# A change to a kernel

A Trainium2 kernel in raw Bass. Each change is traced through the code before it is run; then its result is given, and at the end why.

## The inputs

From the reference program:

~~~python
kernel_name = 'mk_adaln_d1_jaxref_r2_6effe8'
~~~

The reference program's inputs, by name, type and shape:

~~~text
L0_attn_x: float32 [4, 2048, 512]
L0_attn_W_qkv: float32 [512, 1536]
L0_attn_b_qkv: float32 [1536]
L0_attn_W_proj: float32 [512, 512]
L0_attn_b_proj: float32 [512]
L0_ffn_attn_mask: bool [2048, 2048]
L0_ffn_Wg: float32 [512, 16]
L0_ffn_Wq: float32 [16, 512, 64]
L0_ffn_bq: float32 [16, 64]
L0_ffn_Wkv: float32 [16, 512, 128]
L0_ffn_bkv: float32 [16, 128]
L0_ffn_Wo: float32 [16, 64, 512]
L0_ffn_bo: float32 [512]
L0_ffn_ln_g: float32 [512]
L0_ffn_ln_b: float32 [512]
L0_c: float32 [4, 512]
L0_wmod: float32 [512, 3072]
~~~

## The kernel

This version passes the check below. Parts that the changes do not touch are left out, as marked.

~~~python
from contextlib import ExitStack
import concourse.bass as bass
from concourse import mybir
ALU = mybir.AluOpType
ACT = mybir.ActivationFunctionType
AX = mybir.AxisListType
F32 = mybir.dt.float32
F16 = mybir.dt.float16
BF16 = mybir.dt.bfloat16
P = 128
EPS = 1e-5
W_SCALE = 64.0
M_SCALE = 256.0
MASKED = -1e30
def wait_value(count):
    return max(count, 0) if isinstance(count, int) else count
def adaln_block_kernel(nc, x, w_qkv, b_qkv, w_proj, b_proj, ln_g, ln_b, c, w_mod, rope_cos, rope_sin, out):
    B, T, C = x.shape
    N_QKV = w_qkv.shape[1]
    HS = 32
    H = C // HS
    HG = P // HS
    NG = H // HG
    KC = C // P
    NT = T // P
    QC = 512
    TPC = QC // P
    NC_ = T // QC
    GW = HG * 3 * HS
    R = 3 * HS
    RM = R + 2
    SCALE = float(HS) ** -0.5
    STEPS = [(cq, kt) for cq in range(NC_) for kt in range(TPC * (cq + 1))]
    UNITS = [(qt, kc) for qt in range(NT) for kc in range(qt // TPC + 1)]
    NS = len(STEPS)
    assert len(UNITS) == NS
    PAIRS = [s for s, (cq, kt) in enumerate(STEPS) if kt < TPC * cq and kt % 2 == 0]
    NP = len(PAIRS)
    LEAVE = {cq: max(i for i, (q, _) in enumerate(STEPS) if q == cq) + 1 for cq in range(NC_ - 1)}
    LEAVE[NC_ - 1] = -1
    def leaving(s, stage):
        return next((cq for cq, at in LEAVE.items() if at + stage == s), None)
    T0 = (NT - NT // 3 - 1) // 2
    HEAD_AT = {6 + 2 * k: k for k in range(NT)}
# ... lines 45 to 50 stand in the diff
    def tail_at(g, first, last):
        if first:
            return {}
# ... lines 54 to 62 left out
    RING = NG * NS * HG + 2 * NT
    ot_d = nc.dram_tensor("attn_out_T", (B, P, NG, 2, T), F16, kind="Internal").ap()
    mod_d = nc.dram_tensor("modulation", (B, 8, C), F32, kind="Internal").ap()
    w16_d = nc.dram_tensor("w_qkv_halves", (P, 2, KC, N_QKV), F16, kind="Internal").ap()
    with ExitStack() as ctx:
        def sb(name, shape, dt):
            return ctx.enter_context(nc.sbuf_tensor(name, shape, dt))
        def sem(name):
            return ctx.enter_context(nc.semaphore(name))
        hT = sb("hT", [P, 2, KC, T], F16)
        wg = sb("wg", [P, 2, 2, KC, GW], F16)
        wp16 = sb("wp16", [P, 2, KC, C], F16)
        qk = sb("qk", [P, 2, 2, HG, T], F16)
        v32 = sb("v32", [P, 2, NT, HG * HS], F32)
        prob = sb("prob", [P, 3, 2, 2, QC], F32)
        psum2 = sb("psum2", [P, 2, 2, QC], F32)
        bc = sb("bc", [P, 6, C], F32)
# ... lines 80 to 82 left out
        xs = sb("xs", [P, 2, C], F32)
        wk = sb("wk", [P, 2, C], F32)
        x1 = sb("x1", [P, 2, C], F32)
        otin = sb("otin", [P, 2, NG, 2, 2 * P], F16)
# ... lines 87 to 91 left out
        osum = sb("osum", [P, QC], F32)
        dsum = sb("dsum", [P, QC], F32)
        ot16 = sb("ot16", [P, 2, QC], F16)
# ... lines 95 to 98 left out
        ident = sb("ident", [P, P], F32)
# ... lines 100 to 106 left out
        colmod = sb("colmod", [P, 2, KC], F32)
        stats = sb("stats", [P, 2, 6], F32)
        mv = sb("mv", [P, 2, 2], F32)
        mv2 = sb("mv2", [P, 2, 2], F32)
        rstd = sb("rstd", [P, 2, 1], F32)
        rstd2 = sb("rstd2", [P, 2, 1], F32)
# ... lines 113 to 116 left out
        stage_wqkv = stage_w[:, 0:KC * N_QKV].rearrange("p (k n) -> p k n", k=KC)
        stage_wproj = stage_w[:, KC * N_QKV:KC * (N_QKV + C)].rearrange("p (k n) -> p k n", k=KC)
        stage_wmod = qk[:].rearrange("p a b h t -> p (a b h t)").bitcast(F32)[:, 0:KC * 6 * C].rearrange(
            "p (k n) -> p k n", k=KC)
        stage_w16 = prob[:].rearrange("p a b h q -> p (a b h q)").bitcast(F16).rearrange(
            "p (a k n) -> p a k n", a=2, k=KC)
# ... lines 123 to 140 stand in the diff
        head_stat, head_rstd, head_norm, head_hi, head_done = (
            sem(n) for n in ("head_stat", "head_rstd", "head_norm", "head_hi", "head_done"))
        qkv_mm, qkv_evac, rope_a, rope_r, hi2, split, qk_tr, tr_evac = (
            sem(n) for n in ("qkv_mm", "qkv_evac", "rope_a", "rope_r", "hi2", "split", "qk_tr", "tr_evac"))
        ring_full, ring_free = sem("ring_full"), sem("ring_free")
        m_split, m_tr, m_cp, m_dma = (sem(n) for n in ("m_split", "m_tr", "m_cp", "m_dma"))
# ... lines 147 to 160 stand in the diff
        def batches(eng, body):
            body(0, first=True, last=False)
            with eng.Fori(1, B - 1) as b:
                body(b, first=False, last=False)
            return body(B - 1, first=False, last=True)
# ... lines 166 to 174 stand in the diff
                        sp.dma_start(colmod[:, i, :], mod_d[b, i, :].rearrange("(k p) -> p k", p=P)).then_inc(col_ld, 16)
            def load_group(g):
                sp.dma_start(wg[:, g % 2].rearrange("p a k n -> p (a k) n"), w16_d[:, :, :, g * GW:(g + 1) * GW].rearrange(
                    "p a k n -> p (a k) n")).then_inc(wg_ld[g % 2], 16)
                sp.dma_start(bg[:, g % 2, :], b_qkv[g * GW:(g + 1) * GW].rearrange("(a n) -> a n", a=1).to_broadcast(
                    [P, GW])).then_inc(wg_ld[g % 2], 16)
# ... lines 181 to 189 stand in the diff
                sp.dma_start(prow[:, i, :], row.rearrange("(a n) -> a n", a=1).to_broadcast([B, C])).then_inc(row_ld, 16)
            sp.dma_start(cos_sb[:], rope_cos.rearrange("(t p) n -> p t n", p=P)).then_inc(misc_ld, 16)
            sp.dma_start(sin_sb[:], rope_sin.rearrange("(t p) n -> p t n", p=P)).then_inc(misc_ld, 16)
# ... lines 193 to 207 stand in the diff
                    sp.dma_start(qk[R + i:R + i + 1, par, 0, :, :].rearrange("p h (t q) -> p (h t) q", q=P),
                                 mrow[i * HG * NT:(i + 1) * HG * NT, :]).then_inc(m_dma, 16)
            def tail_loads(b, t, xs_use, count):
# ... lines 211 to 217 stand in the diff
                    cq = t // TPC
                    sp.wait_ge(ot_dma, 16 * (NG * NC_ * (b + 1) - NC_ + cq + 1))
# ... lines 220 to 233 stand in the diff
                    if not (last and g >= NG - 2):
                        sp.wait_ge(qkv_evac, NT * (NG * b + g + 1))
                        load_group((g + 2) % NG)
                    tail, head, own = tail_at(g, first, last), head_at(g, last), own_at(g, last)
                    for s in range(NS):
# ... lines 239 to 243 left out
                        if s + 2 in tail:
                            t = tail[s + 2]
                            Z = NT * (b - 1) + t
# ... lines 247 to 258 left out
                        if s + 5 in head:
                            t = head[s + 5]
                            if t >= 2 or first:
                                sp.wait_ge(head_norm, NT * (b + 1) + t - 1)
                            elif t == 0:
                                sp.wait_ge(tail_e, NT * (b - 1) + 2 * T0)
# ... lines 265 to 279 stand in the diff
        def _(pool):
            pool.memset(ident[:], 0.0)
# ... lines 282 to 313 left out
            def head_low(b, t):
                pool.wait_ge(head_hi, NT * b + t + 1)
                pool.tensor_tensor(hT[:, 1, :, t * P:(t + 1) * P], x1[:, t % 2, :].rearrange("p (k q) -> p k q", k=KC),
                                   hT[:, 0, :, t * P:(t + 1) * P], ALU.subtract).then_inc(head_done, 1)
            def add_pair(G, j):
                s = PAIRS[j]
                for p in range(2):
                    pool.wait_ge(exp_done, HG * (NS * G + s + 1) + 2 * p + 2)
                    pool.wait_ge(pair_used, wait_value(NP * G + j))
                    pool.tensor_tensor(psum2[:, p], prob[:, s % 3, p], prob[:, (s + 1) % 3, p],
                                       ALU.add).then_inc(pair_sum, 1)
            def out_norm(G, cq):
                pool.wait_ge(o_rcp, TPC * (NC_ * G + cq + 1))
                pool.tensor_tensor(osum[:], osum[:], dsum[:], ALU.mult).then_inc(o_norm, 1)
            def out_low(G, cq):
                pool.wait_ge(o_hi, NC_ * G + cq + 1)
                pool.tensor_tensor(ot16[:, 1, :], osum[:], ot16[:, 0, :],
                                   ALU.subtract).then_inc(ot_split, 1)
# ... lines 332 to 339 stand in the diff
                if stage == 0:
                    tail_x(b, t, job)
                    pool.drain()
                    pool.wait_ge(ring_free, use + 1)
                    pool.wait_ge(out_dma[i], 16 * (NT // 2 * b + t // 2))
# ... lines 345 to 367 stand in the diff
                inv_std(rstd2[:, t % 2, :], mv2[:, t % 2, :]).then_inc(tail_r2, 1)
            for t in range(NT + 1):
# ... lines 370 to 377 left out
            def body(b, first, last):
# ... lines 379 to 381 left out
                for g in range(NG):
                    G = NG * b + g
                    nxt = not (last and g == NG - 1)
# ... lines 385 to 390 left out
                    for s in range(NS):
                        if nxt:
                            n += N_UNITS[s]
                        if s in tail:
                            uses[tail[s]] = ring_base(b) + n
# ... lines 396 to 402 stand in the diff
                                tail_stage(b - 1, t, stage, uses[t], job)
                        if s in own:
                            tail_x(b, own[s], jobs + NT // 2 + own[s] // 2)
# ... lines 406 to 414 left out
                        for stage, out_stage in ((2, out_norm), (4, out_low)):
                            cq = leaving(s, stage)
# ... lines 417 to 433 stand in the diff
                act.wait_ge(qk_tr, wait_value(N - 2))
                act.copy(qk16[:, t % 3, :, HS:2 * HS], ropeR[:, t % 3, :, 0, :])
                act.copy(qk16[:, t % 3, :, R + 2 * HS:R + 3 * HS], ropeR[:, t % 3, :, 1, :]).then_inc(hi2, 1)
            def transposed(G, par, t):
                act.wait_ge(qk_tr, NT * G + t + 1)
# ... lines 439 to 445 stand in the diff
                        transposed(G, par, t - 3)
            def maxima(G):
                act.wait_ge(m_tr, G + 1)
# ... lines 449 to 455 stand in the diff
                    maxima(G)
                    if not (last and g == NG - 1):
                        qkv(G + 1, (g + 1) % 2)
                    for s, (cq, kt) in enumerate(STEPS):
                        w = QC - P * max(kt - TPC * cq, 0)
                        S = NS * G + s
                        for h in range(HG):
                            p = h // 2
                            act.wait_ge(st_mm, HG * S + h + 1)
                            act.wait_ge(pv_done, wait_value(S - 2 if s >= 3 else NS * G))
                            if s < 3:
                                act.wait_ge(pair_sum, wait_value(2 * NP * G))
                            elif s - 3 in PAIRS or s - 4 in PAIRS:
                                j = PAIRS.index(s - 3 if s - 3 in PAIRS else s - 4)
# ... lines 470 to 477 stand in the diff
                        out = leaving(s, 3)
                        if out is not None and not (out == NC_ - 1 and g == 0 and first):
                            out_high(G - (out == NC_ - 1), out)
                    leave(G, NC_ - 1)
            def leave(G, cq):
                last_step = NS * G + max(i for i, (q, _) in enumerate(STEPS) if q == cq)
                act.wait_ge(pv_done, last_step + 1)
                act.wait_ge(ot_split, wait_value(NC_ * G + cq))
                act.copy(dsum[:], ps_d[:])
                act.copy(osum[:], ps_o[:]).then_inc(o_free, 1)
            def out_high(G, cq):
                act.wait_ge(o_norm, NC_ * G + cq + 1)
# ... lines 490 to 498 stand in the diff
            dve.reciprocal(eT[:], eT[:])
# ... lines 500 to 513 stand in the diff
                src = mod_banks[j][0:B, :]
                gate = prow[:, 3, :]
                sign = prow[:, 4, :]
                if j == 0:
# ... lines 518 to 523 stand in the diff
                    dve.tensor_scalar(rows[:, 4, :], src, 1.0, None, ALU.add)
                else:
# ... lines 526 to 537 left out
                    if j == 2:
                        dve.tensor_scalar(rows[:, 2, :], gate, 1.0 / W_SCALE, None, ALU.mult)
                        dve.tensor_tensor(rows[:, 3, :], gate, prow[:, 0, :], ALU.mult)
# ... lines 541 to 562 stand in the diff
                    for i in range(2):
                        dve.wait_ge(out_dma[i], wait_value(16 * (NT // 2 * (b - 2) + T0)))
                dve.wait_ge(head_done, wait_value(NT * b + t - 1))
                dve.wait_ge(ring_full, use + 1)
                h32 = x1[:, t % 2, :].rearrange("p (k q) -> p k q", k=KC)
                src = ring[n % NBK][:, :].rearrange("p (k q) -> p k q", k=KC)
                for k in range(KC):
                    normed = dve.tensor_scalar(h32[:, k, :], src[:, k, :], colmod[:, 1, k:k + 1], colmod[:, 0, k:k + 1],
                                               ALU.mult, ALU.add)
                normed.then_inc(ring_free, 1)
                dve.drain()
                dve.tensor_copy(hT[:, 0, :, t * P:(t + 1) * P], h32).then_inc(head_hi, 1)
            def qkv(G, g, par):
                for t in range(NT + 2):
                    N = NT * G + t
                    if t < NT:
# ... lines 579 to 581 left out
                        bias = bg[:, par, :].rearrange("p (h n) -> p h n", h=HG)
# ... lines 583 to 610 left out
            def unit_max(h, u, use, n):
                qt, kc = UNITS[u]
                w = min(QC, P * (qt + 1) - QC * kc)
                dve.wait_ge(ring_full, use + 1)
                dve.tensor_reduce(mpart[:, h, qt, kc:kc + 1], ring[n % NBK][:, 0:w], AX.X, ALU.max).then_inc(ring_free, 1)
# ... lines 616 to 624 left out
            def out_reciprocal(G, cq, part):
                dve.wait_ge(o_free, NC_ * G + cq + 1)
                cols = slice(part * P, (part + 1) * P)
                dve.reciprocal(dsum[:, cols], dsum[:, cols]).then_inc(o_rcp, 1)
            def tail_product(b, t, use, n):
                dve.wait_ge(ring_full, use + 1)
                if t >= 2:
                    dve.wait_ge(tail_e, NT * b + t - 1)
                dve.tensor_tensor(wk[:, t % 2, :], ring[n % NBK][:, :], bc[:, 0, :], ALU.mult).then_inc(ring_free, 1)
            def tail_stage(b, t, stage):
                Z = NT * b + t
                i = t % 2
                if stage == 1:
                    dve.wait_ge(tail_x1, Z + 1)
                    dve.bn_stats(stats[:, i, :], x1[:, i, :])
                    dve.drain()
# ... lines 641 to 703 stand in the diff
                base = ring_base(b)
                n = 0
                bank0 = ring_first(b)
                for g in range(NG):
                    G = NG * b + g
                    nxt = not (last and g == NG - 1)
# ... lines 710 to 712 left out
                    for s in range(NS):
# ... lines 714 to 748 left out
                        if s in head:
                            head_evac(b + 1, head[s], base + n, bank0 + n)
                            n += 1
                    if nxt:
# ... lines 753 to 768 stand in the diff
            pe.wait_ge(wm_ld, 16)
            pe.wait_ge(consts, 1)
            for j in range(6):
                for k in range(KC):
                    mm = pe.matmul(mod_banks[j][0:B, :], cT[:, k, :], stage_wmod[:, k, j * C:(j + 1) * C],
                                   start=(k == 0), stop=(k == KC - 1))
                mm.then_inc(mod_mm, 1)
            def head_turn(b, t, use, n):
                pe.wait_ge(head_norm, NT * b + t + 1)
                pe.wait_ge(ring_free, wait_value(use - NBK + 1))
                for k in range(KC):
                    mm = pe.transpose(ring[n % NBK][:, k * P:(k + 1) * P], wk[:, t % 2, k * P:(k + 1) * P], ident[:])
                mm.then_inc(ring_full, 1)
# ... lines 782 to 804 left out
            def turn_tile(G, t):
                N = NT * G + t
                pe.wait_ge(split, N + 1)
                pe.wait_ge(hi2, N + 1)
                pe.wait_ge(tr_evac, wait_value(N - 1))
                for two in range(2):
                    for h in range(HG):
                        o = (two * HG + h) * P
                        mm = pe.transpose(ps_tr[t % 2][0:R, o:o + P], qk16[:, t % 3, h, two * R:(two + 1) * R],
                                          ident16[:])
                mm.then_inc(qk_tr, 1)
            def unit_scores(h, u, par, use, n):
                qt, kc = UNITS[u]
                w = min(QC, P * (qt + 1) - QC * kc)
                diag = kc == qt // TPC
                pe.wait_ge(ring_free, wait_value(use - NBK + 1))
                mm = pe.matmul(ring[n % NBK][:, 0:w], qk[0:R, par, 0, h, qt * P:(qt + 1) * P],
                               qk[0:R, par, 1, h, kc * QC:kc * QC + w], start=True, stop=not diag)
                if diag:
                    mm = pe.matmul(ring[n % NBK][:, w - P:w], identb[:], mask_qk[:], start=False, stop=True)
                mm.then_inc(ring_full, 1)
            def proj(b, t, use, n):
                if t == 0:
                    pe.wait_ge(wproj_split, 1)
                pe.wait_ge(ot_ld[t // 2 % 2], 16 * (NT // 4 * b + t // 4 + 1))
                pe.wait_ge(ring_free, use - NBK + 1)
                q = t % 2 * P
# ... lines 832 to 838 stand in the diff
            def scores(G, par, s, h):
                cq, kt = STEPS[s]
                q0 = P * max(kt - TPC * cq, 0)
# ... lines 842 to 844 left out
                pe.wait_ge(exp_done, wait_value(HG * NS * G + (k - NBK + 1 if k >= NBK else 0)))
                mm = pe.matmul(ps_s[k % NBK][:, 0:w], qk[0:RM, par, 1, h, kt * P:(kt + 1) * P],
                               qk[0:RM, par, 0, h, cq * QC + q0:(cq + 1) * QC], start=True, stop=not diag)
                if diag:
                    mm = pe.matmul(ps_s[k % NBK][:, 0:P], identb[:], mask_kq[:], start=False, stop=True)
                mm.then_inc(st_mm, 1)
            def values(G, par, s):
# ... lines 852 to 856 left out
                for h in range(HG):
                    mm = pe.matmul(ps_o[h * HS:(h + 1) * HS, q0:QC], v32[:, par, kt, h * HS:(h + 1) * HS],
# ... lines 859 to 862 left out
            def denominators(G, s):
                cq, kt = STEPS[s]
                if s - 2 in PAIRS:
                    j = PAIRS.index(s - 2)
                    for h in range(HG):
                        if h % 2 == 0:
                            pe.wait_ge(pair_sum, 2 * (NP * G + j) + h // 2 + 1)
                        mm = pe.matmul(ps_d[h * HS:(h + 1) * HS, :], ones[:], psum2[:, h // 2, h % 2, :],
                                       start=kt == 2, stop=False)
                    mm.then_inc(pair_used, 1)
                if kt >= TPC * cq:
                    q0 = P * (kt - TPC * cq)
                    for h in range(HG):
                        mm = pe.matmul(ps_d[h * HS:(h + 1) * HS, q0:QC], ones[:],
                                       prob[:, s % 3, h // 2, h % 2, 0:QC - q0], start=kt == 0,
# ... lines 878 to 884 stand in the diff
                turn_tile(0, t)
# ... lines 886 to 892 stand in the diff
                bank0 = ring_first(b)
                for g in range(NG):
                    G = NG * b + g
                    par = g % 2
                    nxt = not (last and g == NG - 1)
                    if nxt:
# ... lines 899 to 905 stand in the diff
                    pe.wait_ge(m_cp, G + 1)
                    pe.wait_ge(m_dma, 32 * (G + 1))
                    if g == 0:
                        pe.wait_ge(one_rows, 1)
                    tail, head, own = tail_at(g, first, last), head_at(g, last), own_at(g, last)
                    for s in range(NS + 1):
                        units = step_units(s) if s < NS and nxt else []
# ... lines 913 to 922 stand in the diff
                                denominators(G, s - 1)
                            if place < len(units):
                                u, h = units[place]
# ... lines 926 to 930 left out
                        if s in head:
                            head_turn(b + 1, head[s], base + n, bank0 + n)
# ... lines 933 to 939 stand in the diff
        "L0_ffn_ln_b", "L0_c", "L0_wmod"]
def rope_tables(T, HS):
# ... lines 942 to 967 left out
~~~

## The check

Each version is built for the chip and then run in the instruction-level simulator with its race detector on. The run must end, and the outputs must be finite and agree with the reference within bounds. A version can fail by a data race, a semaphore race, a deadlock, NaN or inf, wrong values, a read of memory that it has not written, or a refusal by the build. The simulator fills memory that was never written with NaN and refuses most reads of bytes that still belong to an earlier tile.

## Change 1, to the kernel above

~~~diff
--- before.py
+++ after.py
@@ -45,6 +45,7 @@
     OWN_AT = {start + 2 * k: TPC * cq + k for cq, start in enumerate((12, 20, 31)) for k in range(TPC)}
     N_UNITS = [5 if s - 3 in PAIRS else 3 if s - 2 in PAIRS else 4 for s in range(NS)]
     assert sum(N_UNITS) == NS * HG
+    LATE_TURNS = {(0, 1): NT - 3, (0, 3): NT - 2, (1, 1): NT - 1}
     def step_units(s):
         k0 = sum(N_UNITS[:s])
         return [(k // HG, k % HG) for k in range(k0, k0 + N_UNITS[s])]
@@ -123,18 +124,25 @@
         rows = qk[:].rearrange("p a b h t -> p (a b h t)").bitcast(F32)[0:B, KC * 6 * C:(KC * 6 + 8) * C].rearrange(
             "p (m n) -> p m n", n=C)
         prow = v32[:].rearrange("p a t n -> p (a t n)")[0:B, 0:5 * C].rearrange("p (m n) -> p m n", n=C)
+        end_x = psum2[:].rearrange("p a h q -> p (a h) q")
+        end_wk, end_x1 = (prob[:].rearrange("p a b h q -> p (a b h) q")[:, TPC * i:TPC * (i + 1), :] for i in range(2))
+        def tail_buffers(b, t):
+            if isinstance(b, int) and b == B - 1 and t >= NT - TPC:
+                i = t - (NT - TPC)
+                return end_x[:, i, :], end_wk[:, i, :], end_x1[:, i, :]
+            return xs[:, t % 2, :], wk[:, t % 2, :], x1[:, t % 2, :]
         NBK = 3
         ps_s = [ctx.enter_context(nc.psum_tensor(f"ps_s{i}", [P, QC], F32)) for i in range(NBK)]
         ps_o = ctx.enter_context(nc.psum_tensor("ps_o", [P, QC], F32))
         ps_d = ctx.enter_context(nc.psum_tensor("ps_d", [P, QC], F32))
         ring = [ctx.enter_context(nc.psum_tensor(f"ring{i}", [P, QC], F32)) for i in range(NBK)]
-        mod_banks = ps_s + [ps_o, ps_d, ring[0]]
+        mod_banks = ps_s + [ps_o, ps_d, ring[2]]
         ps_tr = [bank[:].bitcast(F16) for bank in (ps_o, ps_d)]
         c_ld, w_ld, wm_ld, row_ld, misc_ld = (sem(n) for n in ("c_ld", "w_ld", "wm_ld", "row_ld", "misc_ld"))
         consts, wsplit, silu_e, silu_done, mod_mm, mod_row = (
             sem(n) for n in ("consts", "wsplit", "silu_e", "silu_done", "mod_mm", "mod_row"))
-        mod_read, wproj_split, w_st, ot_dma = (
-            sem(n) for n in ("mod_read", "wproj_split", "w_st", "ot_dma"))
+        w_hi, wproj_split, w_st, ot_dma = (sem(n) for n in ("w_hi", "wproj_split", "w_st", "ot_dma"))
+        turn_done, turn_free, end_split = (sem(n) for n in ("turn_done", "turn_free", "end_split"))
         mod_st, col_ld, bc_ld, one_rows = (sem(n) for n in ("mod_st", "col_ld", "bc_ld", "one_rows"))
         x_ld, ot_ld, out_dma, wg_ld = ([sem(f"{n}{i}") for i in range(2)]
                                              for n in ("x_ld", "ot_ld", "out_dma", "wg_ld"))
@@ -147,14 +155,12 @@
         st_mm, exp_done, pv_done, pair_sum, pair_used = (
             sem(n) for n in ("st_mm", "exp_done", "pv_done", "pair_sum", "pair_used"))
         o_free, o_rcp, o_norm, o_hi, ot_split = (sem(n) for n in ("o_free", "o_rcp", "o_norm", "o_hi", "ot_split"))
-        tail_xg, tail_x1, tail_a, tail_r1, tail_xb, tail_n1, tail_h1, tail_c, tail_r2, tail_n2, tail_e = (
-            sem(n) for n in ("tail_xg", "tail_x1", "tail_a", "tail_r1", "tail_xb", "tail_n1", "tail_h1", "tail_c",
-                             "tail_r2", "tail_n2", "tail_e"))
+        tail_xg, tail_x1, tail_a, tail_r1, tail_xb, tail_c, tail_r2, tail_e = (
+            sem(n) for n in ("tail_xg", "tail_x1", "tail_a", "tail_r1", "tail_xb", "tail_c", "tail_r2", "tail_e"))
         def job_base(b):
             return NT // 2 if isinstance(b, int) and b == 0 else NT * b
         def ring_base(b):
-            prologue = NT + NS * HG
-            return prologue if isinstance(b, int) and b == 0 else prologue + RING * b - NT
+            return NS * HG if isinstance(b, int) and b == 0 else NS * HG + RING * b - NT
         def ring_first(b):
             return ring_base(b if isinstance(b, int) and b == 0 else 1) % NBK
         assert RING % NBK == 0
@@ -166,9 +172,10 @@
         block = ctx.enter_context(nc.Block())
         @block.sync
         def _(sp):
-            def load_x(b, t):
-                sp.wait_ge(mod_st, 16)
-                sp.dma_start(xs[:, t % 2, :], x[b, t * P:(t + 1) * P, :]).then_inc(x_ld[t % 2], 16)
+            def load_x(b, t, to=None):
+                if not isinstance(b, int):
+                    sp.wait_ge(mod_st, 32)
+                sp.dma_start(xs[:, t % 2, :] if to is None else to, x[b, t * P:(t + 1) * P, :]).then_inc(x_ld[t % 2], 16)
             def load_columns(b):
                 with nc.allow_non_contiguous_dma(reason="a batch's columns of the modulation, 1024 words"):
                     for i in range(2):
@@ -181,9 +188,9 @@
             with nc.allow_non_contiguous_dma(reason="c transposed, 2048 words"):
                 for k in range(KC):
                     sp.dma_start(cT[:, k, :], c[:, k * P:(k + 1) * P].rearrange("b p -> p b")).then_inc(c_ld, 16)
-            sp.dma_start(stage_wmod, w_mod.rearrange("(k p) n -> p k n", p=P)).then_inc(wm_ld, 16)
             sp.dma_start(stage_wqkv, w_qkv.rearrange("(k p) n -> p k n", p=P)).then_inc(w_ld, 16)
             sp.dma_start(stage_wproj, w_proj.rearrange("(k p) n -> p k n", p=P)).then_inc(w_ld, 16)
+            sp.dma_start(stage_wmod, w_mod.rearrange("(k p) n -> p k n", p=P)).then_inc(wm_ld, 16)
             for t in range(2):
                 sp.dma_start(xs[:, t, :], x[0, t * P:(t + 1) * P, :]).then_inc(x_ld[t], 16)
             for i, row in enumerate((b_proj, ln_g, ln_b)):
@@ -193,15 +200,19 @@
             sp.wait_ge(wsplit, 1)
             sp.dma_start(w16_d, stage_w16).then_inc(w_st, 16)
             sp.wait_ge(mod_row, 1)
-            sp.dma_start(mod_d, rows).then_inc(mod_st, 16)
+            sp.dma_start(mod_d[:, 0:2, :], rows[:, 0:2, :]).then_inc(mod_st, 16)
             sp.wait_ge(mod_st, 16)
             load_columns(0)
-            sp.wait_ge(w_st, 16)
-            for g in range(2):
-                load_group(g)
             for t in range(2, NT):
                 sp.wait_ge(head_norm, t - 1)
                 load_x(0, t)
+                if t == 3:
+                    sp.wait_ge(w_st, 16)
+                    for g in range(2):
+                        load_group(g)
+                    sp.wait_ge(mod_row, 2)
+                    sp.dma_start(mod_d[:, 2:8, :], rows[:, 2:8, :]).then_inc(mod_st, 16)
+            sp.wait_ge(mod_st, 32)
             def maxima_rows(G, par):
                 sp.wait_ge(m_cp, G + 1)
                 for i in range(2):
@@ -211,7 +222,7 @@
                 Z = NT * b + t
                 if t == 0:
                     sp.wait_ge(tail_e, wait_value(Z))
-                    sp.wait_ge(mod_st, 16)
+                    sp.wait_ge(mod_st, 32)
                     sp.dma_start(bc[:], mod_d[b, 2:8, :].rearrange("(a m) n -> a m n", a=1).to_broadcast(
                         [P, 6, C])).then_inc(bc_ld, 16)
                 if t % TPC == 0:
@@ -220,14 +231,14 @@
                 if t % 2 == 0:
                     if t >= 4:
                         sp.wait_ge(tail_a, Z - 2)
-                    sp.wait_ge(mod_st, 16)
+                    sp.wait_ge(mod_st, 32)
                     sp.dma_start(otin[:, t // 2 % 2], ot_d[b, :, :, :, t * P:(t + 2) * P]).then_inc(ot_ld[t // 2 % 2], 16)
                 sp.wait_ge(xs_use, count)
                 load_x(b, t)
             def store_out(b, t):
                 sp.wait_ge(tail_e, NT * b + t + 1)
-                sp.wait_ge(mod_st, 16)
-                sp.dma_start(out[b, t * P:(t + 1) * P, :], x1[:, t % 2, :]).then_inc(out_dma[t % 2], 16)
+                sp.wait_ge(mod_st, 32)
+                sp.dma_start(out[b, t * P:(t + 1) * P, :], tail_buffers(b, t)[2]).then_inc(out_dma[t % 2], 16)
             def body(b, first, last):
                 for g in range(NG):
                     maxima_rows(NG * b + g, g % 2)
@@ -265,15 +276,18 @@
                             load_x(b + 1, t)
             def store_ot(b, g, cq):
                 sp.wait_ge(ot_split, NC_ * (NG * b + g) + cq + 1)
-                sp.wait_ge(mod_st, 16)
+                sp.wait_ge(mod_st, 32)
                 sp.dma_start(ot_d[b, :, g, :, cq * QC:(cq + 1) * QC], ot16[:]).then_inc(ot_dma, 16)
             batches(sp, body)
-            store_ot(B - 1, NG - 1, NC_ - 1)
-            for t in range(len(OWN_AT), NT):
-                tail_loads(B - 1, t, tail_e, NT * (B - 1) + t - 1)
-                if t > len(OWN_AT):
-                    store_out(B - 1, t - 1)
-            store_out(B - 1, NT - 1)
+            sp.wait_ge(pair_used, NP * NG * B)
+            for t in range(NT - TPC, NT):
+                load_x(B - 1, t, end_x[:, t - (NT - TPC), :])
+            for t in range(NT - TPC, NT, 2):
+                sp.wait_ge(tail_a, NT * (B - 1) + t - 2)
+                sp.dma_start(otin[:, t // 2 % 2, 0:NG - 1], ot_d[B - 1, :, 0:NG - 1, :, t * P:(t + 2) * P]).then_inc(
+                    ot_ld[t // 2 % 2], 16)
+            for t in range(NT - TPC, NT):
+                store_out(B - 1, t)
             for i in range(2):
                 sp.wait_ge(out_dma[i], 16 * B * NT // 2)
         @block.gpsimd
@@ -332,8 +346,9 @@
             def tail_x(b, t, job):
                 if t == 0:
                     pool.wait_ge(bc_ld, 16 * (b + 1))
+                x_, _, _ = tail_buffers(b, t)
                 pool.wait_ge(x_ld[t % 2], 16 * (job + 1))
-                pool.tensor_tensor(xs[:, t % 2, :], xs[:, t % 2, :], bc[:, 1, :], ALU.add).then_inc(tail_xg, 1)
+                pool.tensor_tensor(x_, x_, bc[:, 1, :], ALU.add).then_inc(tail_xg, 1)
             def tail_stage(b, t, stage, use, job):
                 Z = NT * b + t
                 i = t % 2
@@ -345,23 +360,14 @@
                     pool.tensor_tensor(x1[:, i, :], wk[:, i, :], xs[:, i, :], ALU.add).then_inc(tail_x1, 1)
                 elif stage == 1:
                     tail_1(b, t)
-                elif stage == 2:
-                    pool.wait_ge(tail_n1, Z + 1)
-                    pool.tensor_tensor(wk[:, i, :], wk[:, i, :], bc[:, 2, :], ALU.mult)
-                    pool.drain()
-                    pool.tensor_tensor(wk[:, i, :], wk[:, i, :], bc[:, 3, :], ALU.add).then_inc(tail_h1, 1)
                 elif stage == 3:
                     tail_2(b, t)
-                else:
-                    pool.wait_ge(tail_n2, Z + 1)
-                    pool.tensor_tensor(wk[:, i, :], wk[:, i, :], bc[:, 4, :], ALU.mult)
-                    pool.drain()
-                    pool.tensor_tensor(x1[:, i, :], wk[:, i, :], xs[:, i, :], ALU.add).then_inc(tail_e, 1)
                 pool.drain()
             def tail_1(b, t):
                 pool.wait_ge(tail_a, NT * b + t + 1)
                 inv_std(rstd[:, t % 2, :], mv[:, t % 2, :]).then_inc(tail_r1, 1)
-                pool.tensor_tensor(xs[:, t % 2, :], x1[:, t % 2, :], bc[:, 5, :], ALU.add).then_inc(tail_xb, 1)
+                x_, _, x1_ = tail_buffers(b, t)
+                pool.tensor_tensor(x_, x1_, bc[:, 5, :], ALU.add).then_inc(tail_xb, 1)
             def tail_2(b, t):
                 pool.drain()
                 pool.wait_ge(tail_c, NT * b + t + 1)
@@ -396,7 +402,7 @@
                         n += (s in tail) + (s in head) + (s in own)
                         if s - 1 in PAIRS:
                             add_pair(G, PAIRS.index(s - 1))
-                        for stage in range(5):
+                        for stage in (0, 1, 3):
                             if s - 2 * stage in tail:
                                 t = tail[s - 2 * stage]
                                 job = jobs + t // 2 + (NT // 2 if t >= 2 * T0 and not last else 0)
@@ -417,17 +423,33 @@
                             if cq is not None and not (cq == NC_ - 1 and g == 0 and first):
                                 out_stage(G - (cq == NC_ - 1), cq)
             batches(pool, body)
-            out_norm(NG * B - 1, NC_ - 1)
-            out_low(NG * B - 1, NC_ - 1)
-            for t in range(len(OWN_AT), NT):
-                pool.drain()
-                tail_x(B - 1, t, NT * (2 * B - 1) // 2 + t // 2)
-                tail_1(B - 1, t)
-                tail_2(B - 1, t)
+            for t in range(NT - TPC, NT):
+                tail_x(B - 1, t, NT * (2 * B - 1) // 2 + (NT - 2 + t % 2) // 2)
+            for t in range(NT - TPC, NT + 1):
+                if t < NT:
+                    tail_1(B - 1, t)
+                if t > NT - TPC:
+                    tail_2(B - 1, t - 1)
         @block.scalar
         def _(act):
             act.wait_ge(c_ld, 16 * KC)
             act.activation(eT[:], cT[:], ACT.Exp, scale=-1.0).then_inc(silu_e, 1)
+            act.wait_ge(w_ld, 32)
+            act.activation(stage_w16[:, 0], stage_wqkv, ACT.Copy, scale=W_SCALE).then_inc(w_hi, 1)
+            act.activation(wp16[:, 0], stage_wproj, ACT.Copy, scale=W_SCALE).then_inc(w_hi, 1)
+            act.wait_ge(col_ld, 32)
+            act.wait_ge(wproj_split, 1)
+            for t in range(NT):
+                act.wait_ge(turn_done, t + 1)
+                if t >= 2:
+                    act.wait_ge(head_done, t - 1)
+                for k in range(KC):
+                    scaled = act.activation(x1[:, t % 2, k * P:(k + 1) * P], ring[t % NBK][:, k * P:(k + 1) * P],
+                                            ACT.Identity, bias=colmod[:, 0, k:k + 1], scale=colmod[:, 1, k:k + 1])
+                scaled.then_inc(turn_free, 1)
+                act.drain()
+                act.copy(hT[:, 0, :, t * P:(t + 1) * P],
+                         x1[:, t % 2, :].rearrange("p (k q) -> p k q", k=KC)).then_inc(head_hi, 1)
             def second_hi(G, t):
                 N = NT * G + t
                 act.wait_ge(rope_r, N + 1)
@@ -439,7 +461,7 @@
                 act.copy(qk[0:R, par, :, :, t * P:(t + 1) * P].rearrange("p two h q -> p (two h) q"),
                          ps_tr[t % 2][0:R, :].rearrange("p (n q) -> p n q", q=P)).then_inc(tr_evac, 1)
             def qkv(G, par):
-                for t in range(NT + 2):
+                for t in range(NT):
                     if t < NT:
                         second_hi(G, t)
                     if t >= 3:
@@ -449,7 +471,8 @@
                 act.wait_ge(m_dma, 32 * G)
                 act.copy(mrow[:], ring[0][:, 0:P // 2].bitcast(F16)).then_inc(m_cp, 1)
             qkv(0, 0)
-            transposed(0, 0, NT - 1)
+            for t in range(NT - 3, NT):
+                transposed(0, 0, t)
             def body(b, first, last):
                 for g in range(NG):
                     G = NG * b + g
@@ -470,8 +493,8 @@
                                 act.wait_ge(pair_sum, 2 * (NP * G + j) + p + 1)
                             act.activation(prob[:, s % 3, p, h % 2, 0:w], ps_s[(HG * s + h) % NBK][:, 0:w], ACT.Exp,
                                            scale=SCALE).then_inc(exp_done, 1)
-                        if s == 0 and not (last and g == NG - 1):
-                            transposed(G + 1, (g + 1) % 2, NT - 1)
+                            if (s, h) in LATE_TURNS and not (last and g == NG - 1):
+                                transposed(G + 1, (g + 1) % 2, LATE_TURNS[s, h])
                         out = leaving(s, 0)
                         if out is not None:
                             leave(G, out)
@@ -490,9 +513,18 @@
                 act.wait_ge(ot_dma, wait_value(16 * (NC_ * G + cq)))
                 act.copy(ot16[:, 0, :], osum[:]).then_inc(o_hi, 1)
             batches(act, body)
-            out_high(NG * B - 1, NC_ - 1)
         @block.vector
         def _(dve):
+            def head_stats(b, t, job):
+                dve.wait_ge(x_ld[t % 2], 16 * (job + 1))
+                dve.wait_ge(head_rstd, wait_value(NT * b + t - 1))
+                dve.bn_stats(stats[:, t % 2, :], xs[:, t % 2, :])
+                dve.drain()
+                dve.bn_aggr(mv[:, t % 2, :], stats[:, t % 2, :]).then_inc(head_stat, 1)
+            def head_normed(b, t):
+                dve.wait_ge(head_rstd, NT * b + t + 1)
+                dve.tensor_scalar(wk[:, t % 2, :], xs[:, t % 2, :], mv[:, t % 2, 0:1], rstd[:, t % 2, :],
+                                  ALU.subtract, ALU.mult).then_inc(head_norm, 1)
             dve.wait_ge(silu_e, 1)
             dve.tensor_scalar(eT[:], eT[:], 1.0, None, ALU.add)
             dve.drain()
@@ -500,14 +532,12 @@
             dve.drain()
             dve.tensor_tensor(cT[:], cT[:], eT[:], ALU.mult).then_inc(silu_done, 1)
             dve.wait_ge(w_ld, 32)
-            for st in (stage_wqkv, stage_wproj):
-                dve.tensor_scalar(st, st, W_SCALE, None, ALU.mult)
-            dve.drain()
-            for st, dst in ((stage_wqkv, stage_w16), (stage_wproj, wp16)):
-                dve.tensor_copy(dst[:, 0], st)
-            dve.drain()
-            dve.tensor_tensor(stage_w16[:, 1], stage_wqkv, stage_w16[:, 0], ALU.subtract).then_inc(wsplit, 1)
-            dve.tensor_tensor(wp16[:, 1], stage_wproj, wp16[:, 0], ALU.subtract).then_inc(wproj_split, 1)
+            for i, (st, dst, done) in enumerate(((stage_wqkv, stage_w16, wsplit), (stage_wproj, wp16, wproj_split))):
+                dve.wait_ge(w_hi, i + 1)
+                dve.scalar_tensor_tensor(dst[:, 1], st, W_SCALE, dst[:, 0], ALU.mult, ALU.subtract).then_inc(done, 1)
+            for t in range(2):
+                head_stats(0, t, 0)
+                head_normed(0, t)
             dve.wait_ge(row_ld, 48)
             for j in range(6):
                 dve.wait_ge(mod_mm, j + 1)
@@ -518,6 +548,7 @@
                     dve.tensor_copy(rows[:, 0, :], src)
                 elif j == 1:
                     dve.tensor_scalar(rows[:, 1, :], src, 1.0, None, ALU.add)
+                    dve.drain().then_inc(mod_row, 1)
                 elif j == 3:
                     dve.tensor_copy(rows[:, 5, :], src)
                 elif j == 4:
@@ -541,22 +572,11 @@
                     else:
                         dve.tensor_tensor(rows[:, 6, :], gate, prow[:, 1, :], ALU.mult)
                         dve.tensor_tensor(rows[:, 7, :], gate, prow[:, 2, :], ALU.mult)
-                dve.drain().then_inc(mod_read, 1)
             dve.drain().then_inc(mod_row, 1)
             for par in range(2):
                 dve.memset(qk[R:RM, par, 1, :, :], M_SCALE)
             dve.memset(mpart[:], -3e38)
             dve.drain().then_inc(one_rows, 1)
-            def head_stats(b, t, job):
-                dve.wait_ge(x_ld[t % 2], 16 * (job + 1))
-                dve.wait_ge(head_rstd, wait_value(NT * b + t - 1))
-                dve.bn_stats(stats[:, t % 2, :], xs[:, t % 2, :])
-                dve.drain()
-                dve.bn_aggr(mv[:, t % 2, :], stats[:, t % 2, :]).then_inc(head_stat, 1)
-            def head_normed(b, t):
-                dve.wait_ge(head_rstd, NT * b + t + 1)
-                dve.tensor_scalar(wk[:, t % 2, :], xs[:, t % 2, :], mv[:, t % 2, 0:1], rstd[:, t % 2, :],
-                                  ALU.subtract, ALU.mult).then_inc(head_norm, 1)
             def head_evac(b, t, use, n):
                 if t == 0:
                     dve.wait_ge(col_ld, 32 * (b + 1))
@@ -641,63 +661,59 @@
                     dve.bn_aggr(mv[:, i, :], stats[:, i, :]).then_inc(tail_a, 1)
                 elif stage == 2:
                     dve.wait_ge(tail_r1, Z + 1)
-                    dve.tensor_scalar(wk[:, i, :], x1[:, i, :], mv[:, i, 0:1], rstd[:, i, :], ALU.subtract,
-                                      ALU.mult).then_inc(tail_n1, 1)
+                    dve.scalar_tensor_tensor(wk[:, i, :], x1[:, i, :], mv[:, i, 0:1], bc[:, 2, :], ALU.subtract, ALU.mult)
+                    dve.drain()
+                    dve.scalar_tensor_tensor(wk[:, i, :], wk[:, i, :], rstd[:, i, :], bc[:, 3, :], ALU.mult, ALU.add)
+                    dve.drain()
                 elif stage == 3:
-                    dve.wait_ge(tail_h1, Z + 1)
                     dve.bn_stats(stats[:, i, :], wk[:, i, :])
                     dve.drain()
                     dve.bn_aggr(mv2[:, i, :], stats[:, i, :]).then_inc(tail_c, 1)
                 else:
-                    dve.wait_ge(tail_r2, Z + 1)
-                    dve.tensor_scalar(wk[:, i, :], wk[:, i, :], mv2[:, i, 0:1], rstd2[:, i, :], ALU.subtract,
-                                      ALU.mult).then_inc(tail_n2, 1)
+                    tail_third(b, t)
             def tail_first(b, t, use, n):
+                x_, wk_, x1_ = tail_buffers(b, t)
                 Z = NT * b + t
                 i = t % 2
                 dve.wait_ge(ring_full, use + 1)
-                dve.wait_ge(out_dma[t % 2], 16 * (NT // 2 * b + t // 2))
+                if t < NT - TPC:
+                    dve.wait_ge(out_dma[i], 16 * (NT // 2 * b + t // 2))
                 dve.wait_ge(tail_xg, Z + 1)
-                dve.tensor_tensor(wk[:, i, :], ring[n % NBK][:, :], bc[:, 0, :], ALU.mult).then_inc(ring_free, 1)
-                dve.drain()
-                dve.tensor_tensor(x1[:, i, :], wk[:, i, :], xs[:, i, :], ALU.add)
-                dve.drain()
-                dve.bn_stats(stats[:, i, :], x1[:, i, :])
+                dve.tensor_tensor(wk_, ring[n % NBK][:, :], bc[:, 0, :], ALU.mult).then_inc(ring_free, 1)
+                dve.drain()
+                dve.tensor_tensor(x1_, wk_, x_, ALU.add)
+                dve.drain()
+                dve.bn_stats(stats[:, i, :], x1_)
                 dve.drain()
                 dve.bn_aggr(mv[:, i, :], stats[:, i, :]).then_inc(tail_a, 1)
             def tail_second(b, t):
+                _, wk_, x1_ = tail_buffers(b, t)
                 i = t % 2
                 dve.wait_ge(tail_r1, NT * b + t + 1)
-                dve.tensor_scalar(wk[:, i, :], x1[:, i, :], mv[:, i, 0:1], rstd[:, i, :], ALU.subtract, ALU.mult)
-                dve.drain()
-                dve.tensor_tensor(wk[:, i, :], wk[:, i, :], bc[:, 2, :], ALU.mult)
-                dve.drain()
-                dve.tensor_tensor(wk[:, i, :], wk[:, i, :], bc[:, 3, :], ALU.add)
-                dve.drain()
-                dve.bn_stats(stats[:, i, :], wk[:, i, :])
+                dve.scalar_tensor_tensor(wk_, x1_, mv[:, i, 0:1], bc[:, 2, :], ALU.subtract, ALU.mult)
+                dve.drain()
+                dve.scalar_tensor_tensor(wk_, wk_, rstd[:, i, :], bc[:, 3, :], ALU.mult, ALU.add)
+                dve.drain()
+                dve.bn_stats(stats[:, i, :], wk_)
                 dve.drain()
                 dve.bn_aggr(mv2[:, i, :], stats[:, i, :]).then_inc(tail_c, 1)
             def tail_third(b, t):
+                x_, wk_, x1_ = tail_buffers(b, t)
                 i = t % 2
                 dve.wait_ge(tail_r2, NT * b + t + 1)
                 dve.wait_ge(tail_xb, NT * b + t + 1)
-                dve.tensor_scalar(wk[:, i, :], wk[:, i, :], mv2[:, i, 0:1], rstd2[:, i, :], ALU.subtract, ALU.mult)
-                dve.drain()
-                dve.tensor_tensor(wk[:, i, :], wk[:, i, :], bc[:, 4, :], ALU.mult)
-                dve.drain()
-                dve.tensor_tensor(x1[:, i, :], wk[:, i, :], xs[:, i, :], ALU.add).then_inc(tail_e, 1)
-            for t in range(NT + 1):
-                if t < NT:
-                    head_stats(0, t, t // 2)
-                if t >= 1:
-                    head_evac(0, t - 1, t - 1, t - 1)
-                if t < NT:
-                    head_normed(0, t)
+                dve.scalar_tensor_tensor(wk_, wk_, mv2[:, i, 0:1], bc[:, 4, :], ALU.subtract, ALU.mult)
+                dve.drain()
+                dve.scalar_tensor_tensor(x1_, wk_, rstd2[:, i, :], x_, ALU.mult, ALU.add).then_inc(tail_e, 1)
+            for t in range(2, NT):
+                head_stats(0, t, t // 2)
+                dve.wait_ge(turn_done, t - 1)
+                head_normed(0, t)
             dve.wait_ge(misc_ld, 32)
             qkv(0, 0, 0)
             for u in range(NS):
                 for h in range(HG):
-                    unit_max(h, u, NT + HG * u + h, NT + HG * u + h)
+                    unit_max(h, u, HG * u + h, HG * u + h)
             maxima(0)
             def body(b, first, last):
                 jobs = job_base(b)
@@ -753,16 +769,25 @@
                         maxima(G + 1)
                 return n + bank0
             n = batches(dve, body)
+            dve.wait_ge(o_free, NC_ * NG * B)
+            dve.wait_ge(ot_dma, 16 * (NC_ * NG * B - 1))
             for part in range(TPC):
-                out_reciprocal(NG * B - 1, NC_ - 1, part)
-            for t in range(len(OWN_AT), NT + 1):
+                cols = slice(part * P, (part + 1) * P)
+                dve.reciprocal(dsum[:, cols], dsum[:, cols])
+                dve.drain()
+                dve.tensor_tensor(osum[:, cols], osum[:, cols], dsum[:, cols], ALU.mult)
+                dve.drain()
+                dve.tensor_copy(ot16[:, 0, cols], osum[:, cols])
+                dve.drain()
+                dve.tensor_tensor(ot16[:, 1, cols], osum[:, cols], ot16[:, 0, cols], ALU.subtract).then_inc(end_split, 1)
+            for t in range(NT - TPC, NT + 2):
                 if t < NT:
                     tail_first(B - 1, t, ring_base(B - 1) + n - ring_first(B - 1), n)
                     n += 1
-                if t > len(OWN_AT):
-                    tail_third(B - 1, t - 1)
-                if t < NT:
-                    tail_second(B - 1, t)
+                if NT - TPC < t <= NT:
+                    tail_second(B - 1, t - 1)
+                if t > NT - TPC + 1:
+                    tail_third(B - 1, t - 2)
         @block.tensor
         def _(pe):
             pe.wait_ge(silu_done, 1)
@@ -832,7 +857,13 @@
                 i = 0
                 for a, w in ((0, 0), (0, 1), (1, 0)):
                     for k in range(NG):
-                        mm = pe.matmul(ring[n % NBK][:, :], otin[:, t // 2 % 2, k, a, q:q + P], wp16[:, w, k, :],
+                        if k == NG - 1 and isinstance(b, int) and b == B - 1 and t >= NT - TPC:
+                            pe.wait_ge(end_split, t - (NT - TPC) + 1)
+                            qe = (t - (NT - TPC)) * P
+                            att = ot16[:, a, qe:qe + P]
+                        else:
+                            att = otin[:, t // 2 % 2, k, a, q:q + P]
+                        mm = pe.matmul(ring[n % NBK][:, :], att, wp16[:, w, k, :],
                                        start=(i == 0), stop=(i == 3 * NG - 1))
                         i += 1
                 mm.then_inc(ring_full, 1)
@@ -878,7 +909,12 @@
                                        stop=kt == TPC * (cq + 1) - 1)
                     mm.then_inc(pv_done, 1)
             for t in range(NT):
-                head_turn(0, t, t, t)
+                pe.wait_ge(head_norm, t + 1)
+                if t >= NBK:
+                    pe.wait_ge(turn_free, t - NBK + 1)
+                for k in range(KC):
+                    mm = pe.transpose(ring[t % NBK][:, k * P:(k + 1) * P], wk[:, t % 2, k * P:(k + 1) * P], ident[:])
+                mm.then_inc(turn_done, 1)
             pe.wait_ge(head_done, NT)
             qkv(0, 0, None, 32)
             for t in range(NT - 3, NT):
@@ -886,7 +922,7 @@
             pe.wait_ge(tr_evac, NT)
             for u in range(NS):
                 for h in range(HG):
-                    unit_scores(h, u, 0, NT + HG * u + h, NT + HG * u + h)
+                    unit_scores(h, u, 0, HG * u + h, HG * u + h)
             def body(b, first, last):
                 base = ring_base(b)
                 n = 0
@@ -899,7 +935,6 @@
                         if g == NG - 1:
                             pe.wait_ge(head_done, NT * (b + 2))
                         qkv(G + 1, (g + 1) % NG, G, 32 * (NG // 2 * b + (g + 1) // 2 + 1))
-                        turn_tile(G + 1, NT - 3)
                         pe.wait_ge(qkv_evac, NT * (G + 2))
                     else:
                         turn_maxima(G)
@@ -913,10 +948,10 @@
                         for place in range(5):
                             if place < 4 and s < NS:
                                 scores(G, par, s, place)
-                            if place == 1 and s < 2 and nxt:
-                                turn_tile(G + 1, NT - 2 + s)
-                                if s == 1:
-                                    pe.wait_ge(tr_evac, NT * (G + 2))
+                            if (s, place) in LATE_TURNS and nxt:
+                                turn_tile(G + 1, LATE_TURNS[s, place])
+                            if place == 2 and s == 1 and nxt:
+                                pe.wait_ge(tr_evac, NT * (G + 2))
                             if place == 2 and s > 0:
                                 values(G, par, s - 1)
                             if place == 3 and s > 0:
@@ -933,7 +968,7 @@
                             n += 1
                 return n + bank0
             n = batches(pe, body)
-            for t in range(len(OWN_AT), NT):
+            for t in range(NT - TPC, NT):
                 proj(B - 1, t, ring_base(B - 1) + n - ring_first(B - 1), n)
                 n += 1
 _INS = ["L0_attn_x", "L0_attn_W_qkv", "L0_attn_b_qkv", "L0_attn_W_proj", "L0_attn_b_proj", "L0_ffn_ln_g",
~~~

### Trace

**Step 1. Hunks in order.**
- `LATE_TURNS` is added.
- `tail_buffers`, `end_x` (over `psum2`), `end_wk` and `end_x1` (over `prob`) are added. `mod_banks[5]` moves to `ring[2]`.
- Semaphores: `mod_read`, `tail_n1`, `tail_h1`, `tail_n2` go; `w_hi`, `turn_done`, `turn_free`, `end_split` arrive. `ring_base` loses NT.
- SP: `mod_d` is stored in two parts (`mod_st` 16, 32). `load_x` skips the `mod_st` wait for an int `b`. The final loads are rewritten, and the last `store_ot` goes.
- Pool: stages 2 and 4 go, and a new end loop arrives.
- ACT: weight halves and the first batch's head evacuation move here; late `transposed` calls change.
- DVE: fused tail ops, head prologue moved, last attention chunk normalised here.
- PE: `proj` reads `ot16` for the last group, the prologue turns use their own semaphores, and late turns move.

**Step 2. Sizes.** `c` has 2048 words, ring banks of QC=512 hold a row of C, and `OWN_AT` has 12 tiles. So C=512, B=4, KC=4, NG=4, NT=16, T=2048, NC_=4, NS=40.

**Step 3. Ring numbering.** `ring_base(0)` = 160 and `ring_base(1)` = 160+672-16 = 816. Batch 0 consumes 640 units plus 16 heads = 656, and 160+656 = 816. Banks: 160%3 = 1, 816%3 = 0, and RING = 672 divides by 3. Prologue units use `HG * u + h` on both PE and DVE. The counts agree.

**Step 4. Prologue turns.** The PE writes ring[0], ring[1] for t=0,1 while `mod_banks[5]` is ring[2]. Can t=2 overwrite it before DVE reads it? The PE waits `head_norm` 3, which DVE produces after the j loop and its drain. For t=3 it waits `turn_free` 1, ACT's last read of ring[0]. `wk[0]` is rewritten at t=2 only after `turn_done` 1. ACT rewrites x1[0] at t=2 after `head_done` 1. Before `unit_scores`, `head_done` NT covers ACT's last bank reads.

**Step 5. Prologue deadlock?** DVE's t=0,1 statistics and norms need only x loads and Pool's `head_rstd`. Then come `mod_mm`, `mod_row` 1, the column load and ACT. SP at t=3 waits `w_st` and `mod_row` 2; neither needs x tile 4. Pool's order of `head_rstd` and `head_low` is left out, so no finding can rest on it.

**Step 6. Weight staging.** ACT writes `Copy` with scale 64, then `w_hi` 1 and 2. DVE waits each count and forms `st * 64 - hi`, the same values as before. SP's store waits `wsplit`, which follows `w_hi` 1. ACT waits `wproj_split` before touching `hT`; where `stage_w` lies is left out.

**Step 7. Early modulation store.** `rows[:, 0:2]` is drained at j=1 before `mod_row` 1; DVE then writes only rows 2 to 7. SP waits `mod_st` 16 before the second DMA exists, so increments cannot mix.

`rows` lies in `qk` at fp32 words 12288 to 16383, partitions 0 to 3: the par=1, two=1 half. Rows 2 to 7 are h=1..3 there. The first overwrite is ACT's `transposed(1, 1, t)`. Does it wait for the second store? The SP wait for 32 stands before `body`, but PE's `qkv(1)` precedes its `m_dma` wait, so that chain is not available for tiles 0 to 12. The remaining chain is x: loads t=4..15 are issued on the same SP queue after the store, and `x_ld`, `head_done` NT and the PE lead to ACT. The Trainium skill's DMA page says that within one queue of an engine a later completed descriptor guarantees that an earlier one has finished reading, though not writing. The store has at most 4 slices on the lowest-numbered engines, and a 128-partition x load uses all 16. The hazard is a read before a write, so it is ordered on that reading. It remains the weakest spot, since a checker may credit semaphores only.

**Step 8. Late turns.** PE: tile 13 after scores (0,1), 14 after (0,3), 15 after (1,1). ACT calls `transposed` after the same exps. Tile 14 waits `tr_evac` 13, met by ACT's t=12 in `qkv`, whose loop now ends at t=15 with t-3=12. `second_hi(15)` needs `qk_tr` 13, i.e. tiles 0..12. The wait for all of `tr_evac` at s=1, place 2 precedes `values(0)` and `denominators(0)`, which reuse `ps_o` and `ps_d`. Units at s=0,1 read tiles 0 and 1 only.

**Step 9. Body tail.** Stage 2's two fused ops compute ((x1-mean)*g)*rstd+b, the old value, with a drain between. Stage 4 calls `tail_third`, which waits `tail_r2` and `tail_xb`. Its `b` is B-2 or a register there, so the usual buffers are chosen. `tail_e` now comes from DVE only; SP and DVE wait on it with unchanged counts.

**Step 10. End loads.** `pair_used` final frees `psum2`. Can loads for t=13 satisfy a pending `x_ld[1]` wait for t=11? Both old and new end code store only tiles 12 and up, so tile 11's store, which waits `tail_e`, belongs to the body and follows that wait. Tiles 12 and 14 share a semaphore, but Pool waits the combined count: `(NT - 2 + t % 2) // 2` is 7 for every t.

The `otin` loads drop their `ot_dma` wait. The t=8 load waited 16*(16B-1), every store that exists; chunk 3 of groups 0..2 is included. `tail_a` +10 and +12 free the two `otin` halves.

**Step 11. Last chunk.** DVE waits `o_free` 16B and `ot_dma` 16*(16B-1), so `ot16` is free. Reciprocal, product, high and low halves have drains between. The PE waits `end_split` 1..4 and reads `ot16[:, a, qe:qe + P]`, the layout the DMA copied. `prob` slots 0..7 are written after `ring_full` of tile 12, hence after the PE's last denominators.

**Step 12. End pipeline.** DVE: first 12; first 13, second 12; first 14, second 13, third 12. Pool: r1(12); r1(13), r2(12); r1(14), r2(13). Third 12 needs r2(12), which precedes r1(14), so there is no cycle. mv[0] is rewritten by first 14 after second 12; mv2[0] by second 14 after third 12. Pool now runs `tail_2(t-1)` then `tail_1(t+1)` without a drain; whether `inv_std` has scratch is left out.

**Step 13. Weighing.** No certain fault appears. The riskiest access is ACT's first write of `qk` par 1 over `rows`, closed by the x loads queued behind the store. The forecast is a pass, with a data race as the main alternative.

Verdict before the run: it passes the check (chance of passing: 66 in 100).

### Result

The version failed with a data race.

~~~text
RaceCondition: Single-core race (core 0)
WRITE(v32) without proper synchronization with prior op READ(v32) which is DVE instruction #22, but this WRITE is only synchronized with DVE instructions through #20.
Prior Instruction I-16185 : DVE TensorTensor out=[dt.float32@qk_set+13824:[[16384, 4], [1, 512]]] in=[dt.float32@v32_set+1536:[[4096, 4], [1, 512]], dt.float32@v32_set:[[4096, 4], [1, 512]]] op=AluOpType.mult 
Current Instruction I-16191 : DVE TensorCopy wait:S[mod_mm]>=6 out=[dt.float32@v32_set+1536:[[4096, 4], [1, 512]]] in=[dt.float32@ring2_set:[[512, 4], [1, 512]]] 
~~~

## Trying a fix

The message pairs two DVE instructions. The prior `TensorTensor` reads `v32` from word 1536, which is `prow` row 3 or `gate`, and writes `qk` at 13824 = 12288 + 3 * 512: the product into `rows[:, 3, :]` at `j == 2`. The current `TensorCopy` waits `mod_mm` 6 and refills that row from `ring2` at `j == 5`. It is synchronized through #20; the read is #22.

Change 1 deleted `dve.drain().then_inc(mod_read, 1)` from each round. `mod_mm` orders the PE's result, not DVE's earlier read. A repair needs a DVE completion point between rounds; a plain drain at the loop's end covers every row, without the removed semaphore.

Pool's end loop lost its drain likewise: `tail_2(12)` meets `tail_1(14)` with none. A shared scratch in `inv_std` is likely, so that drain returns too.

~~~diff
--- before.py
+++ after.py
@@ -427,4 +427,5 @@
                 tail_x(B - 1, t, NT * (2 * B - 1) // 2 + (NT - 2 + t % 2) // 2)
             for t in range(NT - TPC, NT + 1):
+                pool.drain()
                 if t < NT:
                     tail_1(B - 1, t)
@@ -573,4 +574,5 @@
                         dve.tensor_tensor(rows[:, 6, :], gate, prow[:, 1, :], ALU.mult)
                         dve.tensor_tensor(rows[:, 7, :], gate, prow[:, 2, :], ALU.mult)
+                dve.drain()
             dve.drain().then_inc(mod_row, 1)
             for par in range(2):
~~~

The loop drain completes the `gate` reads of `j == 2` before `j == 5` writes that row. Both drains are unconditional and touch no semaphore, so `mod_row` still reaches 1 and 2 and no wait cycle is added. What may now show is the overwrite of `rows` by `transposed(1, 1, t)`, ordered with the second `mod_d` store only through later x loads on the same rings, or a fault in the new end pipeline. A pass is somewhat more likely. Chance of passing: 68 in 100.

The patched version passed the check.

The pass confirms that the reported race is gone. The `dve.drain()` cures it but orders more than needed: the slot after the j=2 reads would do, and at j=1 and j=5 it adjoins a printed drain. The change's main parts stay. `pool.drain()` rests on a guess about the left-out `inv_std`, and no run tested it alone.

## Why change 1 failed

The rule is that a write needs order after an earlier read of the same bytes even within one engine, and a count raised by the PE gives none between two DVE instructions unless the PE is already ordered after the first of them, which in its printed `mod_mm` loop it is not. It comes from the check's message; before the change the drain that carried `mod_read` met it.

Harm on a chip is unclear and not run. The Trainium skill's PSUM page calls the VectorE queue strict FIFO, and its VectorE page measures stale same-engine reads after writes, gone with one intervening op. That measurement is of a read after a write, while the pair reported here is a write after a read.

The trace in hindsight. Step 1 recorded only that `mod_read` and three other semaphores "go" and never listed the drain on which `mod_read` was incremented. No later step visited it. Step 7 checked the new drain at j=1 and passed on with "DVE then writes only rows 2 to 7", which holds for `rows` and for the store it was judging, but the order among the remaining trips was not examined.

The printed code showed what was missed: `gate = prow[:, 3, :]` is one buffer for all six trips, `if j == 2:` and its `else` both read it, and the printed lines of j=3 and j=4 have no drain. The line that writes the gate is unprinted, but a different gate is needed at j=5, so a rewrite of the buffer was to be expected.

Step 13's "No certain fault appears" therefore rested on an incomplete list. Its chosen risk, the `qk` overwrite, was not the fault reported, and the patched version passed with that access unchanged.

To carry over. When a deleted semaphore's increment hangs on a `drain()`, list what that drain ordered on its own engine, including a scratch row that an unrolled loop reads in one trip and rewrites in a later one.
